# A change to a kernel

A Trainium2 kernel in raw Bass. Each change is traced through the code before it is run; then its result is given, and at the end why.

## The inputs

From the reference program:

~~~python
kernel_name = 'mk_adj_preln_d2_adj_r2_24ec30'
~~~

The reference program's inputs, by name, type and shape:

~~~text
x: float32 [8192, 64]
adj: float32 [8192, 8192]
L0_gnn_t: float32 [1]
L0_gnn_B: float32 [64, 64]
L0_gnn_W1: float32 [65, 128]
L0_gnn_b1: float32 [128]
L0_gnn_W2: float32 [128, 64]
L0_gnn_b2: float32 [64]
L1_gnn_W: float32 [64, 64]
L1_gnn_att_self: float32 [8, 8]
L1_gnn_att_neigh: float32 [8, 8]
L1_gnn_bias: float32 [8, 8]
~~~

## The kernel

This version passes the check below. Parts that the changes do not touch are left out, as marked.

~~~python
from contextlib import ExitStack
import concourse.bass as bass
from concourse import mybir
F32 = mybir.dt.float32
I32 = mybir.dt.int32
U32 = mybir.dt.uint32
ALU = mybir.AluOpType
ACT = mybir.ActivationFunctionType
AX = mybir.AxisListType
P = 128
N = 8192
D = 64
HID = 128
HEADS, HD = 8, 8
NB = N // P
W = 512
S = N // W
TB = W // P
CB = 8
NC = NB // CB
RING = 4
HALF = CB * W // 2
QUAD = 32
FA = D + 2 * HEADS
EPS = 1e-5
SLOPE = 0.2
MASK = 1e10
LEAD = 505.0
HALF_SCORE = 50.0
OG = 8
QG = NB // OG
def build(nc, x, adj, adj_t, w1, w1_t, b1, t_in, w2, b2, b_t, w_gat, w_gat_t, att_self, att_neigh, bias, out):
    with ExitStack() as ctx:
        def sb(name, shape, dt=F32):
            return ctx.enter_context(nc.sbuf_tensor(name, shape, dt))
        def pb(name, shape, dt=F32):
            return ctx.enter_context(nc.psum_tensor(name, shape, dt))
        def sem(name):
            return ctx.enter_context(nc.semaphore(name))
        feats_dram = nc.dram_tensor("feats_dram", (N, D), F32, kind="Internal").ap()
        neigh_dram = nc.dram_tensor("neigh_dram", (HEADS, N), F32, kind="Internal").ap()
# ... lines 42 to 44 left out
        h_t = sb("h_t", [P, N])
# ... lines 46 to 51 left out
        hidden = sb("hidden", [HID, W])
        acc_sb = sb("acc_sb", [P, W])
        row_sb = sb("row_sb", [P, W])
        acc_tq = sb("acc_tq", [P, TB, D + 1])
        tmp = sb("tmp", [P, TB, D])
        cen = sb("cen", [P, TB, D])
        h1 = sb("h1", [P, TB, D])
        h1_t = sb("h1_t", [D, W])
        h_strip = sb("h_strip", [D, W])
        stat = sb("stat", [P, 4, TB])
        rstd = sb("rstd", [P, TB])
        squares = [acc_sb, row_sb]
        pstat = sb("pstat", [P, 5, NB])
        ident = sb("ident", [P, P])
        b_t_twice = sb("b_t_twice", [P, D])
        w1_sb = sb("w1_sb", [D, HID])
        w2_sb = sb("w2_sb", [HID, D])
        hid_bias = sb("hid_bias", [HID, 4])
        b2_row = sb("b2_row", [P, D])
        fold_rows = sb("fold_rows", [P, 1])
        w_ext = sb("w_ext", [D, FA])
        w_gat_t_sb = sb("w_gat_t_sb", [D, D])
        att_diag = sb("att_diag", [D, 2 * HEADS])
        att_col = sb("att_col", [D, 2])
        head_mask = sb("head_mask", [D, HEADS])
        bias_row = sb("bias_row", [P, D])
        eps = sb("eps", [P, 1])
# ... lines 79 to 83 left out
        top_cand = sb("top_cand", [P, TB, 8])
        idx_cand = sb("idx_cand", [P, TB, 8], U32)
        cls_row = sb("cls_row", [P, TB], U32)
        first = sb("first", [P, NB])
        second = sb("second", [P, NB])
        best = sb("best", [P, NB], U32)
        score_max = sb("score_max", [P, S])
        gap = sb("gap", [P, 4, NB])
        good = sb("good", [P, 4])
        flag = sb("flag", [1, 1], I32)
        acc = [pb(f"acc{i}", [P, W]) for i in range(2)]
        row_sums = pb("row_sums", [P, W])
        ps_hid = pb("ps_hid", [P, W])
        ps_acc_bank = pb("ps_acc_bank", [P, W])
        ps_acc = ps_acc_bank[:, 0:TB * (D + 1)].rearrange("q (t f) -> q t f", f=D + 1)
        ps_xb = pb("ps_xb", [P, TB, D])
        ps_turn = pb("ps_turn", [P, W])
        ps_feat = pb("ps_feat", [P, TB, FA])
        consts_in = sem("consts_in")
        att_in = sem("att_in")
        x_b2_done = sem("x_b2_done")
# ... lines 105 to 107 left out
        pool_const = sem("pool_const")
        dve_const = sem("dve_const")
        w_ext_ready = sem("w_ext_ready")
        w_ext_done = sem("w_ext_done")
# ... lines 112 to 114 left out
        pro_var = sem("pro_var")
        pro_recip = sem("pro_recip")
        pro_std = sem("pro_std")
        pro_norm = sem("pro_norm")
        pro_turned = sem("pro_turned")
        pro_h = sem("pro_h")
        pro_xb = sem("pro_xb")
        xb_done = sem("xb_done")
        chunk_in = [sem(f"chunk_in{r}") for r in range(RING)]
        pe_chunk = sem("pe_chunk")
        lo_done = sem("lo_done")
        hi_done = sem("hi_done")
        fold = sem("fold")
        hid_ready = sem("hid_ready")
        hid_done = sem("hid_done")
        strip_h_done = sem("strip_h_done")
# ... lines 131 to 133 left out
        acc_tq_done = sem("acc_tq_done")
# ... lines 135 to 138 left out
        h1_done = sem("h1_done")
        h1_turned = sem("h1_turned")
        h1_t_done = sem("h1_t_done")
        feat_ready = sem("feat_ready")
        feat_done = sem("feat_done")
        feat_stored = sem("feat_stored")
        score_done = sem("score_done")
        runmax_done = sem("runmax_done")
        runmax_turned = sem("runmax_turned")
        cls_top = sem("cls_top")
        cls_done = sem("cls_done")
        cls_row_done = sem("cls_row_done")
        cand_in = sem("cand_in")
# ... lines 152 to 156 left out
        end_chain = sem("end_chain")
# ... lines 158 to 166 left out
        dve_past = sem("dve_past")
# ... lines 168 to 185 left out
        out_by_q = out.rearrange("(t q) d -> q t d", q=P)
        feats_by_q = feats_dram.rearrange("(t q) d -> q t d", q=P)
        classes = adj.rearrange("i (p b) -> (i p) b", b=NB)
        h_by_block = h_t[0:D, :].rearrange("d (p b) -> d b p", b=NB)
        feats_v = feats[:, :].rearrange("q (t f) -> q t f", f=FA)
        pro_banks = [ps_turn[0:D, :].rearrange("d (k q) -> d k q", q=P),
                     ps_acc_bank[0:D, :].rearrange("d (k q) -> d k q", q=P)]
        def slot(n):
            return ring[:, (n % RING) * CB * W:(n % RING + 1) * CB * W]
        def wide(a, k, n=D):
            return a.unsqueeze(2).to_broadcast([P, k, n])
        block = ctx.enter_context(nc.Block())
        @block.sync
        def _(sp):
            for k, (b0, b1_) in enumerate(((0, 2 * CB), (2 * CB, NB))):
                sp.dma_start(x_pb[:, b0:b1_, :], x_by_p[:, b0:b1_, :]).then_inc(x_in[k], 16)
            for n in range(RING):
                sp.dma_start(slot(n), adj_t[n]).then_inc(chunk_in[n % RING], 16)
            sp.dma_start(x_tq[:, :, :], x_by_q).then_inc(x_tq_in, 16)
            def load(s, c):
                sp.wait_ge(pe_chunk, s * NC + (c - RING + 1))
                sp.wait_ge(hi_done, s * NC + (c - RING + 1))
                sp.sem_inc(sp_past, 1)
                src = adj_t[bass.ds(s * NC + c, 1)].rearrange("a p f -> (a p) f")
                sp.dma_start(slot(c), src).then_inc(chunk_in[c % RING], 16)
            def store_feats(s):
                sp.wait_ge(feat_done, s + 1)
                sp.sem_inc(sp_past, 1)
                sp.dma_start(feats_by_q[:, bass.ds(s * TB, TB), :],
                             feats_v[:, bass.ds(s * TB, TB), 0:D]).then_inc(feat_stored, 16)
            for c in range(RING, NC):
                load(0, c)
            with sp.Fori(1, S) as s:
                for c in range(NC):
                    load(s, c)
                store_feats(s - 1)
            store_feats(S - 1)
            for g in range(QG):
                sp.wait_ge(out_done, g + 1)
                ts = slice(g * OG, (g + 1) * OG)
                sp.dma_start(out_by_q[:, ts, :], gathered[:, ts, :]).then_inc(stored, 16)
            sp.wait_ge(stored, 16 * QG)
            sp.wait_ge(flag_done, 1)
            general = sp.value_load(flag[0:1, 0:1], min_val=0, max_val=1)
            with sp.If(general != 0):
                sp.wait_ge(gen_copied, NB // 4)
                sp.dma_start(neigh_dram, h_t[0:HEADS, :]).then_inc(gen_neigh_stored, 16)
                sp.wait_ge(gen_neigh_stored, 16)
                with sp.Fori(0, NB) as ib:
                    sp.wait_ge(gen_head, ib * HEADS + 1)
                    sp.sem_inc(sp_past, 1)
                    rows = adj.rearrange("(t q) j -> t q j", q=P)[bass.ds(ib, 1)]
                    sp.dma_start(ring[:, 0:N], rows.rearrange("a q j -> (a q) j")).then_inc(gen_row_in, 16)
                    with sp.Fori(0, HEADS) as h:
                        sp.wait_ge(gen_head, ib * HEADS + h + 1)
                        sp.sem_inc(sp_past, 1)
                        sp.dma_start(ring[:, N:2 * N], neigh_dram[bass.ds(h, 1), :].to_broadcast([P, N]))\
                            .then_inc(gen_neigh_in, 16)
                    sp.wait_ge(gen_out, ib + 1)
                    sp.sem_inc(sp_past, 1)
                    dst = out.rearrange("(t q) d -> t q d", q=P)[bass.ds(ib, 1)]
                    sp.dma_start(dst.rearrange("a q d -> (a q) d"), tmp[:, 0, :]).then_inc(gen_stored, 16)
                    sp.wait_ge(gen_stored, ib * 16 + 16)
                    sp.sem_inc(sp_past, 1)
        @block.gpsimd
        def _(pool):
            for n, (dst, value) in enumerate(((ones[:, :], 1.0), (eps[:, :], EPS), (ones_cols[:, :], 1.0),
                                              (head_mask[:, :], 1.0), (ident[:, :], 0.0))):
                pool.memset(dst, value).then_inc(pool_const, 1)
                pool.wait_ge(pool_const, n + 1)
            pool.affine_select(out=ident[:, :], in_=ident[:, :], compare_op=ALU.not_equal, fill=1.0,
                               base=0, pattern=[[-1, P]], channel_multiplier=1).then_inc(pool_const, 1)
            pool.wait_ge(pool_const, 6)
            pool.affine_select(out=head_mask[:, :], in_=head_mask[:, :], compare_op=ALU.is_ge, fill=0.0,
                               base=0, pattern=[[-HD, HEADS]], channel_multiplier=1).then_inc(pool_const, 1)
            pool.wait_ge(pool_const, 7)
            pool.affine_select(out=head_mask[:, :], in_=head_mask[:, :], compare_op=ALU.is_ge, fill=0.0,
                               base=HD - 1, pattern=[[HD, HEADS]], channel_multiplier=-1)\
                .then_inc(pool_const, 1)
            pool.wait_ge(pool_const, 8)
            pool.iota(row_base[:, :], pattern=[[P * P, NB]], base=0, channel_multiplier=P)\
                .then_inc(pool_const, 1)
            pool.wait_ge(consts_in, 176)
            pool.wait_ge(x_tq_in, 16)
            pool.tensor_tensor(x_tq[:, :, :], x_tq[:, :, :], b2_row[:, :].unsqueeze(1).to_broadcast([P, NB, D]),
                               ALU.add).then_inc(x_b2_done, 1)
            with pool.Fori(0, S) as s:
                pool.wait_ge(cls_row_done, s + 1)
                pool.sem_inc(pool_past, 1)
                for k in range(TB):
                    pool.indirect_dma_start(
                        out=cand[:, k, :], out_offset=None, in_=classes,
                        in_offset=bass.IndirectOffsetOnAxis(ap=cls_row[:, k:k + 1], axis=0),
                    ).then_inc(cand_in, 16)
            pool.wait_ge(feat_stored, 16 * S)
            pool.wait_ge(best_done, S - 1)
            for t in range(NB):
                if t == NB - TB:
                    pool.wait_ge(best_done, S)
                pool.indirect_dma_start(
                    out=gathered[:, t, :], out_offset=None, in_=feats_dram,
                    in_offset=bass.IndirectOffsetOnAxis(ap=best[:, t:t + 1], axis=0),
                ).then_inc(got[t // OG], 16)
        @block.scalar
        def _(act):
            act.wait_ge(pool_const, 9)
            def load_weights():
                for dst, src in ((w_gat_t_sb[:, :], w_gat_t), (w1_sb[:, :], w1), (w2_sb[:, :], w2),
                                 (hid_bias[:, 0:1], b1), (hid_bias[:, 1:2], w1_t),
                                 (hid_bias[:, 2:3], t_in.to_broadcast([HID, 1])),
                                 (b_t_twice[0:D, :], b_t), (b_t_twice[D:P, :], b_t), (b2_row[:, :], b2.to_broadcast([P, D])),
                                 (w_ext[:, 0:D], w_gat), (bias_row[:, :], bias.to_broadcast([P, D]))):
                    act.dma_start(dst, src).then_inc(consts_in, 16)
                act.dma_start(att_col[:, 0:1], att_self).then_inc(att_in, 16)
                act.dma_start(att_col[:, 1:2], att_neigh).then_inc(att_in, 16)
            def square(g):
                act.wait_ge(pro_centred, g + 1)
                if g >= 2:
                    act.wait_ge(pro_var, g - 1)
                act.activation(squares[g % 2][:, :], x_pb[:, g * CB:(g + 1) * CB, :].rearrange("p b d -> p (b d)"),
                               ACT.Square).then_inc(pro_squared, 1)
            def deviation(g):
                act.wait_ge(pro_var, g + 1)
                act.activation(pstat[:, 3, g * CB:(g + 1) * CB], pstat[:, 2, g * CB:(g + 1) * CB], ACT.Sqrt,
                               bias=eps[:, :], scale=1.0 / D).then_inc(pro_std, 1)
            def place(g):
                act.wait_ge(pro_turned, g + 1)
                for half, src in enumerate(pro_banks):
                    b = g * CB + half * 4
                    act.copy(h_by_block[:, b:b + 4, :], src).then_inc(pro_h, 1)
            for g in range(NC + 2):
                if g < NC:
                    square(g)
                if g == 0:
                    load_weights()
                if 1 <= g <= NC:
                    deviation(g - 1)
                if g >= 2:
                    place(g - 2)
            act.wait_ge(w_ext_ready, 1)
            act.copy(w_ext[:, D:FA], ps_feat[0:D, 0, 0:2 * HEADS]).then_inc(w_ext_done, 1)
            def tanh(s):
                act.wait_ge(hid_ready, s + 1)
                act.activation(hidden[:, :], ps_hid[:, :], ACT.Tanh, bias=hid_bias[:, 3:4])\
                    .then_inc(hid_done, 1)
            def strip_h(s):
                act.copy(h_strip[:, :], h_t[0:D, bass.ds(s * W, W)]).then_inc(strip_h_done, 1)
            def finish_strip(s, parity, last=False):
                act.wait_ge(pe_chunk, s * NC + NC)
                act.copy(acc_sb[:, :], acc[parity][:, :]).then_inc(acc_copied, 1)
                act.copy(row_sb[:, :], row_sums[:, :]).then_inc(rows_copied, 1)
                act.wait_ge(acc_turned, s + 1)
                act.copy(acc_tq[:, :, :], ps_acc[:, :, :]).then_inc(acc_tq_done, 1)
                if not last:
                    strip_h(s + 1)
                act.wait_ge(var_done, s + 1)
                act.activation(stat[:, 3, :], stat[:, 2, :], ACT.Sqrt, bias=eps[:, :], scale=1.0 / D)\
                    .then_inc(std_done, 1)
                act.wait_ge(h1_turned, s + 1)
                act.activation(h1_t[:, :], (ps_hid if last else ps_turn)[0:D, :], ACT.Relu).then_inc(h1_t_done, 1)
                act.wait_ge(feat_ready, s + 1)
                act.copy(feats[:, bass.ds(s * (TB * FA), TB * FA)],
                         ps_feat[:, :, :].rearrange("q t f -> q (t f)")).then_inc(feat_done, 1)
            act.wait_ge(pro_h, 2 * NC)
            strip_h(0)
            act.wait_ge(dve_const, 5)
            tanh(0)
            with act.Fori(0, S // 2 - 1) as r:
                for k in range(2):
                    finish_strip(2 * r + k, k)
                    tanh(2 * r + k + 1)
            finish_strip(S - 2, 0)
# ... lines 358 to 363 left out
                    act.wait_ge(gen_max, n + 1)
                    act.activation(h_t[:, :], h_t[:, :], ACT.Exp, bias=gap[:, 1, 0:1], accum_out=gap[:, 2, 0:1])\
                        .then_inc(gen_exp, 1)
        @block.vector
        def _(dve):
            def constants():
                dve.wait_ge(consts_in, 176)
                dve.wait_ge(att_in, 32)
                dve.wait_ge(pool_const, 9)
                for k in range(2):
                    dve.tensor_scalar(att_diag[:, k * HEADS:(k + 1) * HEADS], head_mask[:, :], att_col[:, k:k + 1],
                                      None, ALU.mult).then_inc(dve_const, 1)
                dve.tensor_tensor(hid_bias[:, 3:4], hid_bias[:, 1:2], hid_bias[:, 2:3], ALU.mult)\
                    .then_inc(dve_const, 1)
                dve.wait_ge(dve_const, 3)
                dve.tensor_tensor(hid_bias[:, 3:4], hid_bias[:, 3:4], hid_bias[:, 0:1], ALU.add)\
                    .then_inc(dve_const, 1)
                dve.tensor_reduce(fold_rows[:, :], ident[:, :].rearrange("p (a b) -> p b a", b=QUAD)[:, 0, :], AX.X, ALU.add)\
                    .then_inc(dve_const, 1)
            def centre(g):
                b = slice(g * CB, (g + 1) * CB)
                dve.wait_ge(x_in[g >= 2], 16)
                dve.tensor_reduce(pstat[:, 0, b], x_pb[:, b, :], AX.X, ALU.add).then_inc(pro_chain, 1)
                dve.wait_ge(pro_chain, 2 * g + 1)
                dve.tensor_scalar(pstat[:, 1, b], pstat[:, 0, b], -1.0 / D, None, ALU.mult).then_inc(pro_chain, 1)
                dve.wait_ge(pro_chain, 2 * g + 2)
                dve.tensor_tensor(x_pb[:, b, :], x_pb[:, b, :], wide(pstat[:, 1, b], CB), ALU.add)\
                    .then_inc(pro_centred, 1)
            def variance(g):
                b = slice(g * CB, (g + 1) * CB)
                dve.wait_ge(pro_squared, g + 1)
                dve.tensor_reduce(pstat[:, 2, b], squares[g % 2][:, :].rearrange("p (b d) -> p b d", d=D),
                                  AX.X, ALU.add).then_inc(pro_var, 1)
            def normalise(g):
                b = slice(g * CB, (g + 1) * CB)
                dve.wait_ge(pro_std, g + 1)
                dve.reciprocal(pstat[:, 4, b], pstat[:, 3, b]).then_inc(pro_recip, 1)
                dve.wait_ge(pro_recip, g + 1)
                dve.scalar_tensor_tensor(x_pb[:, b, :], x_pb[:, b, :], 0.0, wide(pstat[:, 4, b], CB),
                                         ALU.max, ALU.mult).then_inc(pro_norm, 1)
            def fold_chunk(s, c):
                n = s * NC + c
                dve.wait_ge(chunk_in[c % RING], s * (16 * NC // RING) + 16 * (c // RING + 1))
                lo, hi = slot(c)[:, 0:HALF], slot(c)[:, HALF:2 * HALF]
                if c == 0:
                    dve.tensor_tensor(max_lo[:, :], lo, hi, ALU.max).then_inc(hi_done, 1)
                elif c == 1:
                    dve.tensor_tensor(max_hi[:, :], lo, hi, ALU.max).then_inc(hi_done, 1)
                else:
                    dve.wait_ge(hi_done, n)
                    dve.tensor_tensor(max_lo[:, :], max_lo[:, :], lo, ALU.max).then_inc(lo_done, 1)
                    dve.tensor_tensor(max_hi[:, :], max_hi[:, :], hi, ALU.max).then_inc(hi_done, 1)
            def fold_maxima(s):
                dve.wait_ge(hi_done, s * NC + NC)
                dve.wait_ge(lo_done, s * (NC - 2) + NC - 2)
                dve.tensor_tensor(max_lo[:, :], max_lo[:, :], max_hi[:, :], ALU.max).then_inc(fold, 1)
                dve.wait_ge(fold, s * 2 + 1)
                dve.tensor_tensor(max_lo[:, 0:2 * W], max_lo[:, 0:2 * W], max_lo[:, 2 * W:4 * W], ALU.max)\
                    .then_inc(fold, 1)
                dve.wait_ge(fold, s * 2 + 2)
                dve.tensor_tensor(runmax[:, :], max_lo[:, 0:W], max_lo[:, W:2 * W], ALU.max)\
                    .then_inc(runmax_done, 1)
            def search_classes(s):
                ts = bass.ds(s * TB, TB)
                dve.wait_ge(runmax_turned, s + 1)
                dve.sem_inc(dve_past, 1)
                for k in range(TB):
                    dve.max(top_cls[:, k, :], ps_turn[:, k * P:(k + 1) * P]).then_inc(cls_top, 1)
                dve.wait_ge(cls_top, s * TB + TB)
                dve.sem_inc(dve_past, 1)
                for k in range(TB):
                    dve.max_index(idx_cls[:, k, :], top_cls[:, k, :], ps_turn[:, k * P:(k + 1) * P])\
                        .then_inc(cls_done, 1)
                dve.tensor_copy(first[:, ts], top_cls[:, :, 0]).then_inc(top_kept, 1)
                dve.wait_ge(cls_done, s * TB + TB)
                dve.tensor_tensor(cls_row[:, :], idx_cls[:, :, 0], row_base[:, ts], ALU.add)\
                    .then_inc(cls_row_done, 1)
            def search_candidates(s):
                ts = bass.ds(s * TB, TB)
                dve.wait_ge(cand_in, s * (16 * TB) + 16 * TB)
                dve.sem_inc(dve_past, 1)
                for k in range(TB):
                    dve.max(top_cand[:, k, :], cand[:, k, :]).then_inc(cand_top, 1)
                dve.wait_ge(cand_top, s * TB + TB)
                dve.sem_inc(dve_past, 1)
                for k in range(TB):
                    dve.max_index(idx_cand[:, k, :], top_cand[:, k, :], cand[:, k, :]).then_inc(cand_done, 1)
                dve.tensor_tensor(second[:, ts], top_cls[:, :, 1], top_cand[:, :, 1], ALU.max)\
                    .then_inc(top_kept, 1)
                dve.wait_ge(cand_done, s * TB + TB)
                dve.scalar_tensor_tensor(best[:, ts], idx_cls[:, :, 0], float(NB), idx_cand[:, :, 0],
                                         ALU.mult, ALU.add).then_inc(best_done, 1)
            def residual(s):
                x1 = x_tq[:, bass.ds(s * TB, TB), :]
                c0 = s * 6
                dve.wait_ge(acc_tq_done, s + 1)
                dve.tensor_tensor(tmp[:, :, :], ps_xb[:, :, :],
                                  acc_tq[:, :, D:D + 1].to_broadcast([P, TB, D]), ALU.mult).then_inc(chain, 1)
                dve.wait_ge(chain, c0 + 1)
                dve.tensor_tensor(tmp[:, :, :], acc_tq[:, :, 0:D], tmp[:, :, :], ALU.subtract).then_inc(chain, 1)
                dve.wait_ge(chain, c0 + 2)
                dve.tensor_tensor(x1, x1, tmp[:, :, :], ALU.add).then_inc(x1_done, 1)
                dve.wait_ge(x1_done, s + 1)
                dve.sem_inc(dve_past, 1)
                dve.tensor_reduce(stat[:, 0, :], x1, AX.X, ALU.add).then_inc(chain, 1)
                dve.wait_ge(chain, c0 + 3)
                dve.tensor_scalar(stat[:, 1, :], stat[:, 0, :], -1.0 / D, None, ALU.mult).then_inc(chain, 1)
                dve.wait_ge(chain, c0 + 4)
                dve.tensor_tensor(cen[:, :, :], x1, wide(stat[:, 1, :], TB), ALU.add).then_inc(chain, 1)
                dve.wait_ge(chain, c0 + 5)
                dve.tensor_tensor(tmp[:, :, :], cen[:, :, :], cen[:, :, :], ALU.mult).then_inc(chain, 1)
                dve.wait_ge(chain, c0 + 6)
                dve.tensor_reduce(stat[:, 2, :], tmp[:, :, :], AX.X, ALU.add).then_inc(var_done, 1)
            def scale_h1(s):
                dve.wait_ge(std_done, s + 1)
                dve.reciprocal(rstd[:, :], stat[:, 3, :]).then_inc(h1_done, 1)
                dve.wait_ge(h1_done, 2 * s + 1)
                dve.tensor_tensor(h1[:, :, :], cen[:, :, :], wide(rstd[:, :], TB), ALU.mult).then_inc(h1_done, 1)
            def score_bound(s):
                dve.wait_ge(feat_done, s + 1)
                dve.sem_inc(dve_past, 1)
                dve.tensor_reduce(score_max[:, bass.ds(s, 1)], feats_v[:, bass.ds(s * TB, TB), D:FA], AX.XY,
                                  ALU.max, apply_absolute_value=True).then_inc(score_done, 1)
            def strip(s):
                dve.wait_ge(runmax_done, s)
                for c in range(NC):
                    fold_chunk(s, c)
                    if c == 3:
                        search_classes(s - 1)
                        residual(s - 1)
                    if c == 4:
                        scale_h1(s - 1)
                    if c == 6:
                        search_candidates(s - 1)
                dve.wait_ge(runmax_turned, s)
                fold_maxima(s)
                score_bound(s - 1)
            for g in range(NC + 2):
                if g < NC:
                    centre(g)
                if 1 <= g <= NC:
                    variance(g - 1)
                if g >= 2:
# ... lines 507 to 513 left out
            with dve.Fori(1, S) as s:
                strip(s)
            residual(S - 1)
            scale_h1(S - 1)
            search_classes(S - 1)
            search_candidates(S - 1)
            score_bound(S - 1)
            dve.wait_ge(top_kept, 2 * S)
            dve.tensor_scalar(gap[:, 1, :], first[:, :], -1.0, MASK, ALU.add, ALU.mult).then_inc(end_chain, 1)
            dve.tensor_scalar(gap[:, 2, :], second[:, :], -1.0, MASK, ALU.add, ALU.mult).then_inc(end_chain, 1)
            dve.wait_ge(end_chain, 2)
            dve.tensor_tensor(gap[:, 3, :], gap[:, 1, :], gap[:, 2, :], ALU.subtract).then_inc(end_chain, 1)
            dve.wait_ge(end_chain, 3)
            dve.tensor_reduce(good[:, 0:1], gap[:, 3, :], AX.X, ALU.min).then_inc(end_chain, 1)
            dve.wait_ge(score_done, S)
            dve.tensor_reduce(good[:, 1:2], score_max[:, :], AX.X, ALU.max).then_inc(end_chain, 1)
            dve.wait_ge(end_chain, 5)
            dve.tensor_scalar(good[:, 2:3], good[:, 0:1], LEAD, None, ALU.is_ge).then_inc(end_chain, 1)
            dve.wait_ge(end_chain, 6)
            dve.scalar_tensor_tensor(good[:, 3:4], good[:, 1:2], HALF_SCORE, good[:, 2:3], ALU.is_le, ALU.mult)\
                .then_inc(good_done, 1)
            dve.wait_ge(good_count, 1)
            dve.tensor_scalar(flag[:, :], ps_hid[0:1, 0:1], P - 0.5, None, ALU.is_lt).then_inc(flag_done, 1)
            for g in range(QG):
                ts = slice(g * OG, (g + 1) * OG)
                dve.wait_ge(got[g], 16 * OG)
                dve.tensor_tensor(gathered[:, ts, :], gathered[:, ts, :],
                                  bias_row[:, :].unsqueeze(1).to_broadcast([P, OG, D]), ALU.add).then_inc(biased, 1)
                dve.wait_ge(biased, g + 1)
                dve.scalar_tensor_tensor(gathered[:, ts, :].rearrange("q t d -> q (t d)"),
                                         gathered[:, ts, :].rearrange("q t d -> q (t d)"), 0.0,
                                         x_tq[:, ts, :].rearrange("q t d -> q (t d)"),
                                         ALU.max, ALU.add).then_inc(out_done, 1)
            dve.wait_ge(flag_done, 1)
            general = dve.value_load(flag[0:1, 0:1], min_val=0, max_val=1)
            with dve.If(general != 0):
                row, neigh, sc = ring[:, 0:N], ring[:, N:2 * N], h_t[:, :]
                for g in range(NB // 4):
                    dve.wait_ge(gen_turned, g + 1)
                    dve.tensor_copy(h_t[0:HEADS, g * W:(g + 1) * W], acc[g % 2][0:HEADS, :]).then_inc(gen_copied, 1)
                dve.wait_ge(out_done, QG)
                dve.wait_ge(stored, 16 * QG)
                dve.sem_inc(gen_head, 1)
                with dve.Fori(0, NB) as ib:
                    dve.wait_ge(gen_row_in, ib * 16 + 16)
                    dve.tensor_scalar(row, row, -1.0, MASK, ALU.add, ALU.mult).then_inc(gen_mask, 1)
                    with dve.Fori(0, HEADS) as h:
                        n = ib * HEADS + h
# ... lines 562 to 593 left out
        def _(pe):
            def turn_first(g):
                pe.wait_ge(pro_norm, g + 1)
                if g:
                    pe.wait_ge(pro_h, 2 * g)
                for k in range(CB):
                    last = pe.transpose(pro_banks[k // 4][:, k % 4, :], x_pb[:, g * CB + k, :], ident[:, :])
                last.then_inc(pro_turned, 1)
            def products(s, c, parity):
                pe.wait_ge(chunk_in[c % RING], s * (16 * NC // RING) + 16 * (c // RING + 1))
                for b in range(CB):
                    at = (b % 2) * D
                    last = pe.matmul(acc[parity][at:at + D, :], x_pb[:, c * CB + b, :], slot(c)[:, b * W:(b + 1) * W],
                                     start=(c == 0 and b < 2), stop=(c == NC - 1 and b >= CB - 2))
                return last
            def sums(c):
                for b in range(CB):
                    at = (b % 4) * QUAD
                    last = pe.matmul(row_sums[at:at + QUAD, :], ones_cols[:, :], slot(c)[:, b * W:(b + 1) * W],
                                     start=(c == 0 and b < 4), stop=(c == NC - 1 and b >= CB - 4))
                return last
            def chunk(s, c, parity, first=False):
                if c % 2:
                    pe.wait_ge(chunk_in[c % RING], s * (16 * NC // RING) + 16 * (c // RING + 1))
                    sums(c)
                last = products(s, c, parity)
                if c % 2 == 0:
                    if c == 0 and not first:
                        pe.wait_ge(rows_copied, s)
                    last = sums(c)
                last.then_inc(pe_chunk, 1)
            def mlp_hidden(s):
                pe.wait_ge(strip_h_done, s + 1)
                pe.matmul(ps_hid[:, :], w1_sb[:, :], h_strip[:, :], start=True, stop=True).then_inc(hid_ready, 1)
            def turn_sums(s):
                pe.wait_ge(rows_copied, s + 1)
                pe.wait_ge(acc_copied, s + 1)
                pe.wait_ge(hid_done, s + 1)
                for k in range(TB):
                    at = slice(k * P, (k + 1) * P)
                    pe.matmul(ps_acc[:, k, 0:D], acc_sb[:, at], b_t_twice[:, :], start=True, stop=False)
                    pe.matmul(ps_acc[:, k, 0:D], hidden[:, at], w2_sb[:, :], start=False, stop=True)
                    pe.matmul(ps_acc[:, k, D:D + 1], row_sb[:, at], fold_rows[:, :], start=True, stop=True)
                for k in range(TB):
                    last = pe.matmul(ps_xb[:, k, :], h_strip[:, k * P:(k + 1) * P], b_t_twice[0:D, :],
                                     start=True, stop=True)
                last.then_inc(acc_turned, 1)
            def turn_maxima(s):
                pe.wait_ge(runmax_done, s + 1)
                for k in range(TB):
                    last = pe.transpose(ps_turn[:, k * P:(k + 1) * P], runmax[:, k * P:(k + 1) * P], ident[:, :])
                last.then_inc(runmax_turned, 1)
            def turn_h1(s, bank):
                pe.wait_ge(h1_done, 2 * s + 2)
                pe.sem_inc(pe_past, 1)
                for k in range(TB):
                    last = pe.transpose(bank[0:D, k * P:(k + 1) * P], h1[:, k, :], ident[:, :])
                last.then_inc(h1_turned, 1)
            def features(s):
                pe.wait_ge(h1_t_done, s + 1)
                for k in range(TB):
                    last = pe.matmul(ps_feat[:, k, :], h1_t[:, k * P:(k + 1) * P], w_ext[:, :],
                                     start=True, stop=True)
                last.then_inc(feat_ready, 1)
            def strip(s, parity):
                for c in range(NC):
                    if c == 1:
                        turn_maxima(s - 1)
                        turn_sums(s - 1)
                    chunk(s, c, parity)
                    if c == 3:
                        turn_h1(s - 1, ps_turn)
                    if c == 4:
                        features(s - 1)
                    if c == 5:
                        mlp_hidden(s)
            for c in range(NC):
                pe.wait_ge(pro_norm, c + 1)
                chunk(0, c, 0, first=True)
                if c == 0:
                    pe.wait_ge(pool_const, 9)
                turn_first(c)
            pe.wait_ge(dve_const, 2)
            pe.matmul(ps_feat[0:D, 0, 0:2 * HEADS], w_gat_t_sb[:, :], att_diag[:, :],
                      start=True, stop=True).then_inc(w_ext_ready, 1)
            pe.wait_ge(w_ext_done, 1)
            mlp_hidden(0)
            with pe.Fori(0, S // 2 - 1) as r:
                strip(2 * r + 1, 1)
                strip(2 * r + 2, 0)
            strip(S - 1, 1)
            turn_maxima(S - 1)
# ... lines 686 to 688 left out
            pe.wait_ge(good_done, 1)
            pe.matmul(ps_hid[0:1, 0:1], good[:, 3:4], ones[:, :], start=True, stop=True).then_inc(good_count, 1)
            pe.wait_ge(flag_done, 1)
            general = pe.value_load(flag[0:1, 0:1], min_val=0, max_val=1)
            with pe.If(general != 0):
                for g in range(NB // 4):
                    if g >= 2:
                        pe.wait_ge(gen_copied, g - 1)
                    for k in range(4):
                        last = pe.transpose(acc[g % 2][0:HEADS, k * P:(k + 1) * P],
                                            feats_v[:, g * 4 + k, D + HEADS:FA], ident[:, :])
                    last.then_inc(gen_turned, 1)
                with pe.Fori(0, NB) as ib:
                    with pe.Fori(0, HEADS) as h:
                        n = ib * HEADS + h
                        def turn(g):
                            if g >= 2:
                                pe.wait_ge(gen_p_copied, n * (NB // 4) + g - 1)
                            for k in range(4):
                                j = g * 4 + k
                                last = pe.transpose(acc[g % 2][:, k * P:(k + 1) * P],
                                                    h_t[:, j * P:(j + 1) * P], ident[:, :])
                            last.then_inc(gen_p_turned, 1)
# ... lines 712 to 724 left out
def kernel(x, adj, L0_gnn_t, L0_gnn_B, L0_gnn_W1, L0_gnn_b1, L0_gnn_W2, L0_gnn_b2,
# ... lines 726 to 730 left out
    w1 = np.asarray(L0_gnn_W1)
    w_gat = np.asarray(L1_gnn_W)
    tiles = adj.reshape(S, W, P, NC, CB).transpose(0, 3, 2, 4, 1)
# ... lines 734 to 752 left out
    ins = [nc.dram_tensor(n, a.shape, mybir.dt.from_np(a.dtype), kind="ExternalInput").ap() for n, a in arrays.items()]
    out = nc.dram_tensor("out", (N, D), F32, kind="ExternalOutput").ap()
# ... lines 755 to 758 left out
~~~

## The check

Each version is built for the chip and then run in the instruction-level simulator with its race detector on. The run must end, and the outputs must be finite and agree with the reference within bounds. A version can fail by a data race, a semaphore race, a deadlock, NaN or inf, wrong values, a read of memory that it has not written, or a refusal by the build. The simulator fills memory that was never written with NaN and refuses most reads of bytes that still belong to an earlier tile.

## Change 1, to the kernel above

~~~diff
--- before.py
+++ after.py
@@ -56,20 +56,21 @@
         tmp = sb("tmp", [P, TB, D])
         cen = sb("cen", [P, TB, D])
         h1 = sb("h1", [P, TB, D])
-        h1_t = sb("h1_t", [D, W])
-        h_strip = sb("h_strip", [D, W])
+        h1_t = sb("h1_t", [P, W // 2])
+        h_strip = sb("h_strip", [P, W // 2])
         stat = sb("stat", [P, 4, TB])
         rstd = sb("rstd", [P, TB])
         squares = [acc_sb, row_sb]
         pstat = sb("pstat", [P, 5, NB])
         ident = sb("ident", [P, P])
         b_t_twice = sb("b_t_twice", [P, D])
-        w1_sb = sb("w1_sb", [D, HID])
+        b_t_diag = sb("b_t_diag", [P, 2 * D])
+        w1_sb = sb("w1_sb", [P, HID])
         w2_sb = sb("w2_sb", [HID, D])
         hid_bias = sb("hid_bias", [HID, 4])
         b2_row = sb("b2_row", [P, D])
-        fold_rows = sb("fold_rows", [P, 1])
-        w_ext = sb("w_ext", [D, FA])
+        fold_rows = sb("fold_rows", [P, D])
+        w_ext = sb("w_ext", [P, 2 * FA])
         w_gat_t_sb = sb("w_gat_t_sb", [D, D])
         att_diag = sb("att_diag", [D, 2 * HEADS])
         att_col = sb("att_col", [D, 2])
@@ -87,15 +88,13 @@
         first = sb("first", [P, NB])
         second = sb("second", [P, NB])
         best = sb("best", [P, NB], U32)
-        score_max = sb("score_max", [P, S])
         gap = sb("gap", [P, 4, NB])
         good = sb("good", [P, 4])
         flag = sb("flag", [1, 1], I32)
         acc = [pb(f"acc{i}", [P, W]) for i in range(2)]
         row_sums = pb("row_sums", [P, W])
         ps_hid = pb("ps_hid", [P, W])
-        ps_acc_bank = pb("ps_acc_bank", [P, W])
-        ps_acc = ps_acc_bank[:, 0:TB * (D + 1)].rearrange("q (t f) -> q t f", f=D + 1)
+        ps_acc = pb("ps_acc", [P, TB, 2 * D])
         ps_xb = pb("ps_xb", [P, TB, D])
         ps_turn = pb("ps_turn", [P, W])
         ps_feat = pb("ps_feat", [P, TB, FA])
@@ -118,8 +117,6 @@
         pro_norm = sem("pro_norm")
         pro_turned = sem("pro_turned")
         pro_h = sem("pro_h")
-        pro_xb = sem("pro_xb")
-        xb_done = sem("xb_done")
         chunk_in = [sem(f"chunk_in{r}") for r in range(RING)]
         pe_chunk = sem("pe_chunk")
         lo_done = sem("lo_done")
@@ -142,7 +139,6 @@
         feat_ready = sem("feat_ready")
         feat_done = sem("feat_done")
         feat_stored = sem("feat_stored")
-        score_done = sem("score_done")
         runmax_done = sem("runmax_done")
         runmax_turned = sem("runmax_turned")
         cls_top = sem("cls_top")
@@ -189,7 +185,7 @@
         h_by_block = h_t[0:D, :].rearrange("d (p b) -> d b p", b=NB)
         feats_v = feats[:, :].rearrange("q (t f) -> q t f", f=FA)
         pro_banks = [ps_turn[0:D, :].rearrange("d (k q) -> d k q", q=P),
-                     ps_acc_bank[0:D, :].rearrange("d (k q) -> d k q", q=P)]
+                     ps_acc[0:D, :, :]]
         def slot(n):
             return ring[:, (n % RING) * CB * W:(n % RING + 1) * CB * W]
         def wide(a, k, n=D):
@@ -250,22 +246,23 @@
         @block.gpsimd
         def _(pool):
             for n, (dst, value) in enumerate(((ones[:, :], 1.0), (eps[:, :], EPS), (ones_cols[:, :], 1.0),
-                                              (head_mask[:, :], 1.0), (ident[:, :], 0.0))):
+                                              (head_mask[:, :], 1.0), (b_t_diag[:, :], 0.0), (w_ext[:, :], 0.0),
+                                              (ident[:, :], 0.0))):
                 pool.memset(dst, value).then_inc(pool_const, 1)
                 pool.wait_ge(pool_const, n + 1)
             pool.affine_select(out=ident[:, :], in_=ident[:, :], compare_op=ALU.not_equal, fill=1.0,
                                base=0, pattern=[[-1, P]], channel_multiplier=1).then_inc(pool_const, 1)
-            pool.wait_ge(pool_const, 6)
+            pool.wait_ge(pool_const, 8)
             pool.affine_select(out=head_mask[:, :], in_=head_mask[:, :], compare_op=ALU.is_ge, fill=0.0,
                                base=0, pattern=[[-HD, HEADS]], channel_multiplier=1).then_inc(pool_const, 1)
-            pool.wait_ge(pool_const, 7)
+            pool.wait_ge(pool_const, 9)
             pool.affine_select(out=head_mask[:, :], in_=head_mask[:, :], compare_op=ALU.is_ge, fill=0.0,
                                base=HD - 1, pattern=[[HD, HEADS]], channel_multiplier=-1)\
                 .then_inc(pool_const, 1)
-            pool.wait_ge(pool_const, 8)
+            pool.wait_ge(pool_const, 10)
             pool.iota(row_base[:, :], pattern=[[P * P, NB]], base=0, channel_multiplier=P)\
                 .then_inc(pool_const, 1)
-            pool.wait_ge(consts_in, 176)
+            pool.wait_ge(consts_in, 16 * 15)
             pool.wait_ge(x_tq_in, 16)
             pool.tensor_tensor(x_tq[:, :, :], x_tq[:, :, :], b2_row[:, :].unsqueeze(1).to_broadcast([P, NB, D]),
                                ALU.add).then_inc(x_b2_done, 1)
@@ -288,13 +285,15 @@
                 ).then_inc(got[t // OG], 16)
         @block.scalar
         def _(act):
-            act.wait_ge(pool_const, 9)
+            act.wait_ge(pool_const, 11)
             def load_weights():
-                for dst, src in ((w_gat_t_sb[:, :], w_gat_t), (w1_sb[:, :], w1), (w2_sb[:, :], w2),
+                for dst, src in ((w_gat_t_sb[:, :], w_gat_t), (w1_sb[0:D, :], w1), (w1_sb[D:P, :], w1), (w2_sb[:, :], w2),
                                  (hid_bias[:, 0:1], b1), (hid_bias[:, 1:2], w1_t),
                                  (hid_bias[:, 2:3], t_in.to_broadcast([HID, 1])),
-                                 (b_t_twice[0:D, :], b_t), (b_t_twice[D:P, :], b_t), (b2_row[:, :], b2.to_broadcast([P, D])),
-                                 (w_ext[:, 0:D], w_gat), (bias_row[:, :], bias.to_broadcast([P, D]))):
+                                 (b_t_twice[0:D, :], b_t), (b_t_twice[D:P, :], b_t),
+                                 (b_t_diag[0:D, 0:D], b_t), (b_t_diag[D:P, D:2 * D], b_t),
+                                 (b2_row[:, :], b2.to_broadcast([P, D])),
+                                 (w_ext[0:D, 0:D], w_gat), (w_ext[D:P, FA:FA + D], w_gat), (bias_row[:, :], bias.to_broadcast([P, D]))):
                     act.dma_start(dst, src).then_inc(consts_in, 16)
                 act.dma_start(att_col[:, 0:1], att_self).then_inc(att_in, 16)
                 act.dma_start(att_col[:, 1:2], att_neigh).then_inc(att_in, 16)
@@ -323,32 +322,36 @@
                 if g >= 2:
                     place(g - 2)
             act.wait_ge(w_ext_ready, 1)
-            act.copy(w_ext[:, D:FA], ps_feat[0:D, 0, 0:2 * HEADS]).then_inc(w_ext_done, 1)
+            for k in range(2):
+                half = slice(k * D, (k + 1) * D)
+                act.copy(w_ext[half, k * FA + D:(k + 1) * FA], ps_feat[half, 0, 0:2 * HEADS]).then_inc(w_ext_done, 1)
             def tanh(s):
                 act.wait_ge(hid_ready, s + 1)
                 act.activation(hidden[:, :], ps_hid[:, :], ACT.Tanh, bias=hid_bias[:, 3:4])\
                     .then_inc(hid_done, 1)
             def strip_h(s):
-                act.copy(h_strip[:, :], h_t[0:D, bass.ds(s * W, W)]).then_inc(strip_h_done, 1)
+                for k in range(2):
+                    act.copy(h_strip[k * D:(k + 1) * D, :], h_t[0:D, bass.ds(s * W + k * (W // 2), W // 2)])\
+                        .then_inc(strip_h_done, 1)
             def finish_strip(s, parity, last=False):
                 act.wait_ge(pe_chunk, s * NC + NC)
                 act.copy(acc_sb[:, :], acc[parity][:, :]).then_inc(acc_copied, 1)
                 act.copy(row_sb[:, :], row_sums[:, :]).then_inc(rows_copied, 1)
                 act.wait_ge(acc_turned, s + 1)
-                act.copy(acc_tq[:, :, :], ps_acc[:, :, :]).then_inc(acc_tq_done, 1)
+                act.copy(acc_tq[:, :, :], ps_acc[:, :, 0:D + 1]).then_inc(acc_tq_done, 1)
                 if not last:
                     strip_h(s + 1)
                 act.wait_ge(var_done, s + 1)
                 act.activation(stat[:, 3, :], stat[:, 2, :], ACT.Sqrt, bias=eps[:, :], scale=1.0 / D)\
                     .then_inc(std_done, 1)
                 act.wait_ge(h1_turned, s + 1)
-                act.activation(h1_t[:, :], (ps_hid if last else ps_turn)[0:D, :], ACT.Relu).then_inc(h1_t_done, 1)
+                act.activation(h1_t[:, :], (ps_hid if last else ps_turn)[:, 0:W // 2], ACT.Relu).then_inc(h1_t_done, 1)
                 act.wait_ge(feat_ready, s + 1)
                 act.copy(feats[:, bass.ds(s * (TB * FA), TB * FA)],
                          ps_feat[:, :, :].rearrange("q t f -> q (t f)")).then_inc(feat_done, 1)
             act.wait_ge(pro_h, 2 * NC)
             strip_h(0)
-            act.wait_ge(dve_const, 5)
+            act.wait_ge(dve_const, 4)
             tanh(0)
             with act.Fori(0, S // 2 - 1) as r:
                 for k in range(2):
@@ -367,9 +370,9 @@
         @block.vector
         def _(dve):
             def constants():
-                dve.wait_ge(consts_in, 176)
+                dve.wait_ge(consts_in, 16 * 15)
                 dve.wait_ge(att_in, 32)
-                dve.wait_ge(pool_const, 9)
+                dve.wait_ge(pool_const, 11)
                 for k in range(2):
                     dve.tensor_scalar(att_diag[:, k * HEADS:(k + 1) * HEADS], head_mask[:, :], att_col[:, k:k + 1],
                                       None, ALU.mult).then_inc(dve_const, 1)
@@ -378,8 +381,10 @@
                 dve.wait_ge(dve_const, 3)
                 dve.tensor_tensor(hid_bias[:, 3:4], hid_bias[:, 3:4], hid_bias[:, 0:1], ALU.add)\
                     .then_inc(dve_const, 1)
-                dve.tensor_reduce(fold_rows[:, :], ident[:, :].rearrange("p (a b) -> p b a", b=QUAD)[:, 0, :], AX.X, ALU.add)\
+                dve.tensor_reduce(pstat[:, 0, 0:1], ident[:, :].rearrange("p (a b) -> p b a", b=QUAD)[:, 0, :], AX.X, ALU.add)\
                     .then_inc(dve_const, 1)
+                dve.wait_ge(dve_const, 5)
+                dve.tensor_copy(fold_rows[:, :], pstat[:, 0, 0:1].to_broadcast([P, D])).then_inc(dve_const, 1)
             def centre(g):
                 b = slice(g * CB, (g + 1) * CB)
                 dve.wait_ge(x_in[g >= 2], 16)
@@ -479,11 +484,6 @@
                 dve.reciprocal(rstd[:, :], stat[:, 3, :]).then_inc(h1_done, 1)
                 dve.wait_ge(h1_done, 2 * s + 1)
                 dve.tensor_tensor(h1[:, :, :], cen[:, :, :], wide(rstd[:, :], TB), ALU.mult).then_inc(h1_done, 1)
-            def score_bound(s):
-                dve.wait_ge(feat_done, s + 1)
-                dve.sem_inc(dve_past, 1)
-                dve.tensor_reduce(score_max[:, bass.ds(s, 1)], feats_v[:, bass.ds(s * TB, TB), D:FA], AX.XY,
-                                  ALU.max, apply_absolute_value=True).then_inc(score_done, 1)
             def strip(s):
                 dve.wait_ge(runmax_done, s)
                 for c in range(NC):
@@ -497,7 +497,6 @@
                         search_candidates(s - 1)
                 dve.wait_ge(runmax_turned, s)
                 fold_maxima(s)
-                score_bound(s - 1)
             for g in range(NC + 2):
                 if g < NC:
                     centre(g)
@@ -517,7 +516,6 @@
             scale_h1(S - 1)
             search_classes(S - 1)
             search_candidates(S - 1)
-            score_bound(S - 1)
             dve.wait_ge(top_kept, 2 * S)
             dve.tensor_scalar(gap[:, 1, :], first[:, :], -1.0, MASK, ALU.add, ALU.mult).then_inc(end_chain, 1)
             dve.tensor_scalar(gap[:, 2, :], second[:, :], -1.0, MASK, ALU.add, ALU.mult).then_inc(end_chain, 1)
@@ -525,8 +523,9 @@
             dve.tensor_tensor(gap[:, 3, :], gap[:, 1, :], gap[:, 2, :], ALU.subtract).then_inc(end_chain, 1)
             dve.wait_ge(end_chain, 3)
             dve.tensor_reduce(good[:, 0:1], gap[:, 3, :], AX.X, ALU.min).then_inc(end_chain, 1)
-            dve.wait_ge(score_done, S)
-            dve.tensor_reduce(good[:, 1:2], score_max[:, :], AX.X, ALU.max).then_inc(end_chain, 1)
+            dve.wait_ge(feat_done, S)
+            dve.tensor_reduce(good[:, 1:2], feats_v[:, :, D:FA], AX.XY, ALU.max, apply_absolute_value=True)\
+                .then_inc(end_chain, 1)
             dve.wait_ge(end_chain, 5)
             dve.tensor_scalar(good[:, 2:3], good[:, 0:1], LEAD, None, ALU.is_ge).then_inc(end_chain, 1)
             dve.wait_ge(end_chain, 6)
@@ -623,20 +622,28 @@
                     last = sums(c)
                 last.then_inc(pe_chunk, 1)
             def mlp_hidden(s):
-                pe.wait_ge(strip_h_done, s + 1)
-                pe.matmul(ps_hid[:, :], w1_sb[:, :], h_strip[:, :], start=True, stop=True).then_inc(hid_ready, 1)
+                pe.wait_ge(strip_h_done, 2 * s + 2)
+                for k in range(2):
+                    half = slice(k * D, (k + 1) * D)
+                    last = pe.matmul(ps_hid[:, k * (W // 2):(k + 1) * (W // 2)], w1_sb[half, :], h_strip[half, :],
+                                     start=True, stop=True)
+                last.then_inc(hid_ready, 1)
             def turn_sums(s):
                 pe.wait_ge(rows_copied, s + 1)
                 pe.wait_ge(acc_copied, s + 1)
                 pe.wait_ge(hid_done, s + 1)
+                halves = [(k, slice(half, half + D), slice(k * P + half, k * P + half + D))
+                          for k in range(TB) for half in (0, D)]
+                for k, to, at in halves:
+                    pe.matmul(ps_acc[to, k, D:2 * D], row_sb[:, at], fold_rows[:, :], start=True, stop=True)
                 for k in range(TB):
-                    at = slice(k * P, (k + 1) * P)
-                    pe.matmul(ps_acc[:, k, 0:D], acc_sb[:, at], b_t_twice[:, :], start=True, stop=False)
-                    pe.matmul(ps_acc[:, k, 0:D], hidden[:, at], w2_sb[:, :], start=False, stop=True)
-                    pe.matmul(ps_acc[:, k, D:D + 1], row_sb[:, at], fold_rows[:, :], start=True, stop=True)
-                for k in range(TB):
-                    last = pe.matmul(ps_xb[:, k, :], h_strip[:, k * P:(k + 1) * P], b_t_twice[0:D, :],
-                                     start=True, stop=True)
+                    for _, to, at in halves[2 * k:2 * k + 2]:
+                        pe.matmul(ps_acc[to, k, 0:D], acc_sb[:, at], b_t_twice[:, :], start=True, stop=False)
+                    for _, to, at in halves[2 * k:2 * k + 2]:
+                        pe.matmul(ps_acc[to, k, 0:D], hidden[:, at], w2_sb[:, :], start=False, stop=True)
+                for m in range(2):
+                    last = pe.matmul(ps_xb[:, :, :].rearrange("q (h m) d -> q m h d", m=2)[:, m],
+                                     h_strip[:, m * P:(m + 1) * P], b_t_diag[:, :], start=True, stop=True)
                 last.then_inc(acc_turned, 1)
             def turn_maxima(s):
                 pe.wait_ge(runmax_done, s + 1)
@@ -646,14 +653,15 @@
             def turn_h1(s, bank):
                 pe.wait_ge(h1_done, 2 * s + 2)
                 pe.sem_inc(pe_past, 1)
-                for k in range(TB):
-                    last = pe.transpose(bank[0:D, k * P:(k + 1) * P], h1[:, k, :], ident[:, :])
+                for m in range(2):
+                    last = pe.transpose(bank[:, m * P:(m + 1) * P],
+                                        h1[:, 2 * m:2 * m + 2, :].rearrange("q t d -> q (t d)"), ident[:, :])
                 last.then_inc(h1_turned, 1)
             def features(s):
                 pe.wait_ge(h1_t_done, s + 1)
-                for k in range(TB):
-                    last = pe.matmul(ps_feat[:, k, :], h1_t[:, k * P:(k + 1) * P], w_ext[:, :],
-                                     start=True, stop=True)
+                for m in range(2):
+                    last = pe.matmul(ps_feat[:, 2 * m:2 * m + 2, :].rearrange("q t f -> q (t f)"),
+                                     h1_t[:, m * P:(m + 1) * P], w_ext[:, :], start=True, stop=True)
                 last.then_inc(feat_ready, 1)
             def strip(s, parity):
                 for c in range(NC):
@@ -671,12 +679,15 @@
                 pe.wait_ge(pro_norm, c + 1)
                 chunk(0, c, 0, first=True)
                 if c == 0:
-                    pe.wait_ge(pool_const, 9)
+                    pe.wait_ge(pool_const, 11)
                 turn_first(c)
             pe.wait_ge(dve_const, 2)
-            pe.matmul(ps_feat[0:D, 0, 0:2 * HEADS], w_gat_t_sb[:, :], att_diag[:, :],
-                      start=True, stop=True).then_inc(w_ext_ready, 1)
-            pe.wait_ge(w_ext_done, 1)
+            for k in range(2):
+                last = pe.matmul(ps_feat[k * D:(k + 1) * D, 0, 0:2 * HEADS], w_gat_t_sb[:, :], att_diag[:, :],
+                                 start=True, stop=True)
+            last.then_inc(w_ext_ready, 1)
+            pe.wait_ge(dve_const, 6)
+            pe.wait_ge(w_ext_done, 2)
             mlp_hidden(0)
             with pe.Fori(0, S // 2 - 1) as r:
                 strip(2 * r + 1, 1)
~~~

### Trace

1. Hunks in order.
- SBUF shapes: `h1_t`, `h_strip` become [128,256]; `w1_sb` [128,128]; new `b_t_diag` [128,128]; `fold_rows` [128,64]; `w_ext` [128,160].
- `score_max` removed; `ps_acc` becomes its own [128,4,128] PSUM tensor, one bank.
- Semaphores `pro_xb`, `xb_done`, `score_done` removed.
- `pro_banks[1]` becomes `ps_acc[0:D, :, :]`.
- GpSimd: seven memsets instead of five; `pool_const` waits 6, 7, 8 become 8, 9, 10; `consts_in` 240.
- ScalarE: `pool_const` 11; 15 weight DMAs; two `w_ext` copies; two `strip_h` copies; `acc_tq` and `h1_t` sources; `dve_const` 4.
- VectorE: `consts_in` 240, `pool_const` 11; `fold_rows` built through `pstat[:, 0, 0:1]`; `score_bound` removed, one final reduce behind `feat_done`.
- TensorE: `mlp_hidden` in two partition halves; `turn_sums` in column tiles; `ps_xb`, `turn_h1`, `features` packed in pairs; new waits `pool_const` 11, `dve_const` 6, `w_ext_done` 2.

2. Count `pool_const` in the passing code. Five memsets give 1..5. The `ident` select gives 6, and `wait_ge(pool_const, 6)` follows it. The first `head_mask` select gives 7 (wait 7), the second 8 (wait 8), `iota` 9. Consumers wait for 9. The count matches the constants, so each increment is 1.

3. Count `pool_const` after the change. The tuple holds `ones`, `eps`, `ones_cols`, `head_mask`, `b_t_diag`, `w_ext`, `ident`: seven, n = 0..6, values 1..7, each met by `wait_ge(pool_const, n + 1)`. The `ident` select gives 8, wait 8 passes. `head_mask` select gives 9, wait 9. Second select gives 10, wait 10. `iota` gives 11. ScalarE, VectorE and TensorE wait for 11. No wait is unreachable.

4. `consts_in`: `w_gat_t_sb`, two `w1_sb`, `w2_sb`, three `hid_bias` (7), two `b_t_twice` (9), two `b_t_diag` (11), `b2_row` (12), two `w_ext` (14), `bias_row` (15). 15 × 16 = 240 is the full count. The zero memsets of `b_t_diag` and `w_ext` finish before these DMAs, because `act.wait_ge(pool_const, 11)` heads the ScalarE stream.

5. `dve_const`: two `att_diag` (1, 2), `hid_bias` (3, 4), reduce (5), `fold_rows` copy (6). `tanh(0)` needs `hid_bias[:, 3:4]`. VectorE increments: value 4 comes from the add, issued behind wait 3. Could the reduce supply the fourth increment instead? It is queued after the add, and the Trainium skill, page "PSUM — Partial Sum Buffer", states the VectorE queue is strict FIFO. `tanh(0)` also waits on `hid_ready`, which follows `pe.wait_ge(dve_const, 6)`, so the data is ordered anyway. The new scratch `pstat[:, 0, 0:1]` is also written by `centre(0)` and read by its `tensor_scalar`, all on VectorE with `pro_chain` waits. The call site of `constants()` is left out, so its place relative to `centre(0)` is not traced.

6. `w_ext`: the two matmuls write `ps_feat[0:64, 0, 0:16]` and `[64:128, 0, 0:16]`, column tiles on disjoint partitions. ScalarE copies them to `w_ext[0:64, 64:80]` and `[64:128, 144:160]` after `w_ext_ready`. The result is block-diagonal, and TensorE waits for `w_ext_done` 2.

7. `turn_h1` and `features`. For m = 0, `h1[:, 0:2, :]` is [q, (t d)] and transposes to partitions t·64+d, columns 0:128; m = 1 holds t = 2, 3 in columns 128:256. `h1_t[:, m*128:(m+1)*128]` times block-diagonal `w_ext` gives 160 columns: t = 2m in 0:80, t = 2m+1 in 80:160, matching `ps_feat[:, 2m:2m+2, :]`. `ps_feat` has 320 floats, inside one bank. Values agree.

8. `strip_h(s)`: partitions 0:64 get nodes s·512+0..255, partitions 64:128 get +256..511. The second copy reads partitions 0:64 and writes 64:128. The passing code has no such shift on ScalarE, but both starts are quadrant boundaries and equal in count. Count: 2 per strip; `mlp_hidden(0)` waits 2, s = 7 waits 16, s = 15 waits 32. `strip_h` is called for 0 and for s+1 up to 15, giving 32.

9. `ps_xb`: with `q (h m) d`, slot k = 2h + m. Matmul m takes `h_strip[:, m*128:(m+1)*128]`: half h holds nodes h·256 + m·128 + q = k·128 + q. `b_t_diag` routes half h to columns h·64. The output is two runs of 64 with a step of 128, inside one bank. Values agree.

10. `turn_sums`. Eight single matmuls fill `ps_acc[to, k, 64:128]` with row sums; column 64 is the one copied by `ps_acc[:, :, 0:D + 1]`. Then for each k: start matmuls on partitions 0:64 and 64:128, then the accumulating ones. The second start clears only quadrants 2 and 3, so the group on quadrants 0 and 1 keeps its bits. Groups of k close before k+1 opens. Every read byte is written. `fold_rows` is ready through `dve_const` 6.

11. `mlp_hidden`. k = 0: `pe.matmul(ps_hid[:, 0:256], w1_sb[0:64, :], h_strip[0:64, :])`. k = 1: `pe.matmul(ps_hid[:, 256:512], w1_sb[64:128, :], h_strip[64:128, :])`. The operand start partitions are 0 and 64, so these are two different row tiles of the array. Both write all 128 partitions of `ps_hid`, [128,512] fp32, a single 2 KiB bank, all four quadrants. Is anything between them? The loop has no wait; only `last.then_inc(hid_ready, 1)` follows the second. Do disjoint columns help? The Trainium skill, page "PSUM — Partial Sum Buffer", states that different row tiles cannot access one bank at the same time, that software must synchronise them, and that two such writes into one bank and quadrant raised the collision error at four or more fp32 columns. The page "TensorE: Matmul & The Clock Gate" states that matmuls in distinct row groups run concurrently, starting a few nanoseconds apart, so program order does not separate them. Each writes 256 columns. This is an unordered bank conflict, first at `mlp_hidden(0)` and again on every strip.

12. Removed `score_bound(s - 1)` carried `dve.wait_ge(feat_done, s)`. Did it order anything else? `feat_done` s implied that ScalarE had read `ps_turn` into `h1_t` for strip s−1 and had copied `ps_feat`; VectorE then went on to increment `cls_row_done` and `h1_done`. TensorE's next `turn_maxima` write to `ps_turn` follows `features`, which waits for `h1_t_done`. The next `features` write to `ps_feat` waits for `h1_t_done` s+1 on ScalarE, issued after the previous copy; `score_bound` also gave a completion chain through `h1_done`. Without it, `scale_h1` waits for `std_done`, from ScalarE instructions later in the same FIFO queue. This is a lesser point, met later than step 11. The final reduce waits for `feat_done` = 16 and keeps `end_chain` at 5.

13. Weighing. Counts on `pool_const`, `consts_in`, `dve_const`, `strip_h_done` and `w_ext_done` close, so no hang is expected, and the packed layouts give the same values. The fault certain on every schedule is step 11: two row tiles writing the `ps_hid` bank with no wait. The `pstat` scratch depends on unseen lines and would also be a race. The forecast is a data race as a PSUM bank conflict in `mlp_hidden(0)`.

Verdict before the run: it fails with a data race (chance of passing: 17 in 100).

### Result

The version failed with a data race.

~~~text
PsumBankConflict: PSUM bank conflict (core 0): PE WRITE(ps_hid) and the earlier PE WRITE(ps_hid) both use PSUM bank 3, partitions 0-31, and nothing orders them: the earlier instruction is PE instruction #195 and engine PE is only synchronized with PE instructions through #194. PSUM collision: two Tensor Engine matmuls from different row tiles (stationary operands at SBUF partitions 0 and 64, tiling mode 64x128) write the same PSUM bank quadrant (partitions 0-127 and 0-127) without ordering. The PE array runs different row tiles of one tiling mode concurrently; on trn2 this is NRT error 1004 (PSUM_COLLISION) at 4 or more fp32 columns per matmul and silently wrong sums at 1-2 columns.
Prior Instruction I-1607 :  PE Matmult wait:S[strip_h_done]>=2 out=[dt.float32@ps_hid_set:[[512, 128], [1, 256]]] in=[dt.float32@h_strip_set:[[256, 64], [1, 256]], dt.float32@w1_sb_set:[[128, 64], [1, 128]]] start_tensor_calc=True stop_tensor_calc=True tile_size=(64, 128) tile_position=(0, 0) 
Current Instruction I-1608 :  PE Matmult out=[dt.float32@ps_hid_set+256:[[512, 128], [1, 256]]] in=[dt.float32@h_strip_set+16384:[[256, 64], [1, 256]], dt.float32@w1_sb_set+8192:[[128, 64], [1, 128]]] start_tensor_calc=True stop_tensor_calc=True tile_size=(64, 128) tile_position=(64, 0)  update:S[hid_ready]++1
~~~

## Trying a fix

Step 11 found this fault. Instructions I-1607 and I-1608 are its k = 0 and k = 1 matmuls, at tile positions (0, 0) and (64, 0), and both write ps_hid in bank 3. Synchronization ends at #194, before #195, so the second needs a completion wait on the first.

~~~diff
--- before.py
+++ after.py
@@ -123,4 +123,5 @@
         hi_done = sem("hi_done")
         fold = sem("fold")
+        hid_half = sem("hid_half")
         hid_ready = sem("hid_ready")
         hid_done = sem("hid_done")
@@ -626,7 +627,9 @@
                 for k in range(2):
                     half = slice(k * D, (k + 1) * D)
+                    if k:
+                        pe.wait_ge(hid_half, s + 1)
                     last = pe.matmul(ps_hid[:, k * (W // 2):(k + 1) * (W // 2)], w1_sb[half, :], h_strip[half, :],
                                      start=True, stop=True)
-                last.then_inc(hid_ready, 1)
+                    last.then_inc(hid_ready if k else hid_half, 1)
             def turn_sums(s):
                 pe.wait_ge(rows_copied, s + 1)
~~~

The first matmul of strip s raises hid_half to s + 1 on completion, and the second waits for that value, so the two row tiles no longer overlap in ps_hid. hid_ready still rises once per strip, so tanh keeps its count. One semaphore replaces three removed ones. The remaining risk is a later fault that this early stop hid, in turn_sums, in the ps_feat reuse after score_bound left, or in left-out lines. Chance of passing: 77 in 100.

The patched version passed the check.

The pass confirms that the `hid_half` wait orders the two row tiles, at `mlp_hidden(0)` and on every later strip; the patched version was not run on a chip. It cures the fault and gives up only the overlap of those two matmuls; both halves stay packed. The code shows another place: `w1_sb` could carry zero blocks, as `w_ext` does, so that both matmuls read 128 rows.

## Why change 1 failed

The rule is in the Trainium skill, page "PSUM — Partial Sum Buffer": different row tiles must not access one bank at the same time, and software must synchronise them. The page reports error 1004 from four fp32 columns up, so a chip would be harmed too (not run). Before the change, one matmul from partition 0 wrote the whole of `ps_hid`, so no second row tile existed in `mlp_hidden`.

The trace in hindsight. Step 11 decided it. Step 13 went too far in saying that the `pstat` scratch "would also be a race": the patch leaves the scratch as it was, and the patched version passed.

Step 5 left the `pstat[:, 0, 0:1]` scratch open on left-out lines. Step 8 accepted the partition-shifted `strip_h` copy on quadrant starts and equal counts, with no rule cited. Step 12 rested the `ps_feat` reuse on ScalarE queue order. The patch touches none of the three, and the check accepted the patched version; that settles nothing for the chip.

To carry over. When one matmul is split into several whose operands start at different SBUF partitions, check whether their outputs share a PSUM bank and quadrant with no wait between them. Disjoint columns of the bank do not protect different row tiles.
